# Category-conditioned linear layer with capacity-limited top-1 mixture-of-experts feed-forward

A Trainium2 kernel in raw Bass, and a series of changes to it. Each change is traced through the code, then its result is given.

The kernel multiplies 4096 tokens of width 512 by the condition matrix of their batch (4 batches, 8 chunks of 512 tokens, 32 tiles of 128), routes each token to one of 8 experts with 512 places each, and runs the experts' two-layer network on gathered rows. The condition and expert products use a HI part made by ScalarE and a LO part made by VectorE, and three partial products are summed in PSUM. SP loads x from chunk 1 on (ScalarE's queue loads chunk 0), condition matrices and expert weights into the four `stage` slots and further x buffers; Pool stores `h_rows` except the last chunk, which SP stores, gathers expert rows and scatters the output. The lists `M_TURN`, `ROUTE`, `SPLIT_X`, `SPLIT_W` and their like place side work at steps of a loop over the 32 tiles. Every engine runs its own in-order stream, and only counted semaphores order the engines and the DMAs against each other.

## The inputs

The reference program's inputs, by name, type and shape:

~~~text
x: float32 [4, 1024, 512]
itok_B_0_63: int32 [4]
L0_cond_W: float32 [64, 512, 512]
L0_cond_b: float32 [64, 512]
L0_ffn_Wr: float32 [512, 8]
L0_ffn_W1: float32 [8, 512, 2048]
L0_ffn_W2: float32 [8, 2048, 512]
~~~

## The kernel

This version passes the check below. Parts that the changes do not touch are left out, as marked.

~~~python
import concourse.bass as bass
from concourse import mybir
from contextlib import ExitStack
def moe_kernel(nc, x, x_t, cat, cond_w, cond_wt, cond_b, cond_br, w_r, w_1, w_2, out, h_rows):
    f32, f32r = mybir.dt.float32, mybir.dt.float32r
    bf16, f16, u32 = mybir.dt.bfloat16, mybir.dt.float16, mybir.dt.uint32
    ALU = mybir.AluOpType
    ACTF = mybir.ActivationFunctionType
    AX = mybir.AxisListType
    P = 128
    TOKENS, D = x.shape
    E = w_r.shape[1]
    F = w_1.shape[2]
    CATS = cond_w.shape[0]
    BATCH = cat.shape[1]
    CAP = TOKENS // E
    DK = D // P
    CH = 512
    TPC = CH // P
    NCH = TOKENS // CH
    NT = TOKENS // P
    CPB = NCH // BATCH
    SB = CAP // P
    FT = F // P
    QF = CH // P
    QN = F // CH
    HB = 2 * QF
    HI, LO = 0, 1
    TPB = TPC * CPB
    G = 32
    M_TURN = [4, 9, 14, 19]
    M_SUM = [5, 10, 15, 20]
    ROUTE = [6, 7, 11, 12, 16, 17, 21, 22]
    CHOOSE = [8, 13, 18, 23]
    PLACE = [9, 14, 19, 25]
    FILL = [11, 16, 21, 27]
    SPLIT_X = [None, None] + [(TPC * (c - 1), TPC * (c - 1) + 1) for c in range(2, NCH)]
    SPLIT_W = [None] + [tuple(2 * TPC * b - n for n in (3, 3, 2, 1)) for b in range(1, BATCH)]
    KEEP_FIRST, KEEP_GATHER, KEEP_BLOCK = 14, 20, 2
    SPLIT_W1 = [NT - 8, NT - 5]
    TURN = {2 * QF - 1: (0, 1), 3 * QF - 1: (2, 3)}
    Q = 6
    SKIP = 2 * TOKENS
    G = 32
    NG = CAP // G
    NQ = P // G
    ctx = ExitStack()
    with ctx:
        def sb(name, shape, dt):
            return ctx.enter_context(nc.sbuf_tensor(name, shape, dt))
        def sem(name):
            return ctx.enter_context(nc.semaphore(name))
        stage = sb("stage", [P, 4, DK, CH], f32)
        with nc.sbuf_tensor("x_more", [P, 2, DK, CH], f32) as x_more:
# ... lines 55 to 60 left out
        rows = sb("rows", [P, 2, TPC, D], f32)
        b_rows = sb("b_rows", [P, BATCH, D], f32)
        select = sb("select", [P, TPB, CAP], bf16)
        logits_t = sb("logits_t", [P, CPB, P], f32)
        m_rows = sb("m_rows", [P, P], f32)
        ident = sb("ident", [P, P], f32)
        iota_c = sb("iota_c", [P, CAP], f16)
        before = sb("before", [P, P], bf16)
        ones = sb("ones", [P, P], bf16)
        wr32 = sb("wr32", [P, DK, G], f32)
        m32 = sb("m32", [P, 2, DK, G], f32)
        b_col = sb("b_col", [P, BATCH, DK], f32)
        cat_sb = sb("cat_sb", [1, BATCH], mybir.dt.int32)
        bias_g = sb("bias_g", [P, 2], f32)
        zeros = sb("zeros", [P, CH], bf16)
        first_e = sb("first_e", [P, TPB, E], f32)
        top = sb("top", [P, TPB], f32)
        diff = sb("diff", [P, TPB, E], f32)
        score = sb("score", [P, TPB, E], f32)
        best = sb("best", [P, TPB], f32)
        onehot = sb("onehot", [P, TPB, E], bf16)
        count = sb("count", [P, 2, E], bf16)
        added = sb("added", [P, E], f32)
# ... lines 84 to 88 left out
        packed = sb("packed", [P, TPB, E, Q], bf16)
        ranks = sb("ranks", [P, TPB, E], f32)
        place_all = sb("place_all", [P, NT], f32)
        drop_f = sb("drop_f", [P, NT], f32)
        drop_all = sb("drop_all", [P, NT], u32)
        table = sb("table", [P, SB, E, Q], f32)
        tok_f = sb("tok_f", [P, E, SB], f32)
        hole = sb("hole", [P, E, SB], f32)
        tok_all = sb("tok_all", [P, E, SB], u32)
        put_all = sb("put_all", [P, E, SB], u32)
        p_low = sb("p_low", [P, E, SB], f32)
        part = sb("part", [P, 1], f32)
        spread_w = sb("spread_w", [P, NQ, NQ, G], f32)
        idx_all = sb("idx_all", [P, E, NG], u32)
        p_all = sb("p_all", [P, E, SB], f32)
        p_cur = sb("p_cur", [P, SB], f32)
        y_ps = ctx.enter_context(nc.psum_tensor("y_ps", [P, SB, D], f32))
        acc_ps = ctx.enter_context(nc.psum_tensor("acc_ps", [P, 2, CH], f32))
        tp_ps = ctx.enter_context(nc.psum_tensor("tp_ps", [P, 2, CH], f32))
        cond_ps = [acc_ps[:, 0, :], acc_ps[:, 1, :], tp_ps[:, 1, :]]
        def cond_bank(n):
            return y_ps[:, 3, :] if n == TPC - 1 else cond_ps[n if n < TPC else (n - TPC) % 3]
        table_ps = y_ps[:, 0, 0:SB * E * Q].rearrange("p (s n) -> p s n", s=SB)
        turned_ps = y_ps[:, 1, 0:CPB * P].rearrange("p (c n) -> p c n", c=CPB)
        tok_ps = y_ps[:, 1, 0:CPB * P].rearrange("p (t g) -> p t g", t=TPB)[:, :, 0:E]
        rank_ps = y_ps[:, 2, 0:TPB * E]
        idx_ps = y_ps[:, 1, 0:NQ * E * SB].rearrange("p (q e s) -> p q e s", q=NQ, e=E)
        m_ps = y_ps[:, 3, 0:P]
        bias_ps = y_ps[:, 3, P:P + 1]
        turn_ps = tp_ps[:, 0, 0:P]
        s_cat = sem("cat_loaded")
        s_const = sem("small_loaded")
        s_wr0 = sem("wr_zeroed")
        s_brow = [sem(f"bias_rows{b}_loaded") for b in range(BATCH)]
        s_x0 = [sem(f"first_xt_block{k}") for k in range(DK)]
        s_w0 = [sem(f"first_cond_block{k}") for k in range(DK)]
        s_stage = [sem(f"stage{n}_full") for n in range(4)]
        s_xin = [s_stage[2], s_stage[3], sem("xt_in2_full"), sem("xt_in3_full")]
        s_mask = sem("masks_made")
        s_turn = sem("m_turned")
        s_turnc = sem("m_turned_copied")
        s_m = sem("m_product_done")
# ... lines 131 to 171 left out
        A_LOADS = [BATCH, BATCH - 1, 1, 2]
# ... lines 173 to 181 left out
        def _(sp):
            def load_w1(e, q, slot):
                sp.dma_start(stage[:, slot, :, :],
                             w1_v[:, bass.ds(e, 1), :, q * CH:(q + 1) * CH].rearrange("p o k f -> p (o k) f")
                             ).then_inc(s_stage[slot], 16)
            def load_w2(n, slot):
                sp.dma_start(stage[:, 2 + slot, :, :],
                             w2_v[:, bass.ds(n, 1), :, :].rearrange("p o k d -> p (o k) d")
                             ).then_inc(s_stage[2 + slot], 16)
            sp.dma_start(cat_sb[0:1, :], cat).then_inc(s_cat, 16)
            sp.wait_ge(s_cat, 16)
            def load_cat(b):
                return sp.value_load(cat_sb[0:1, b:b + 1], min_val=0, max_val=CATS - 1)
            cats = [load_cat(0)]
            def cond_view(b):
                return cond_w[bass.ds(cats[b], 1), :, :].rearrange("o (k p) h -> p (o k) h", p=P)
            for k in range(DK):
                sp.dma_start(stage[:, 1, k, :], cond_view(0)[:, k, :]).then_inc(s_w0[k], 16)
            def load_cond_wt(b):
                sp.dma_start(stage[:, 0, :, :], cond_wt[bass.ds(cats[b], 1), :, :].rearrange(
                    "o (p k) d -> p (o k) d", p=P)).then_inc(s_stage[0], 16)
            def load_xt(c):
                sp.dma_start(x_in[c % 4], xt_v[:, :, c * CH:(c + 1) * CH]).then_inc(s_xin[c % 4], 16)
            def load_bias_rows(b):
                sp.dma_start(b_rows[:, b, :], cond_br[bass.ds(cats[b], 1), :].to_broadcast([P, D])
                             ).then_inc(s_brow[b], 16)
            load_xt(1)
            load_bias_rows(0)
            load_cond_wt(0)
            cats += [load_cat(b) for b in range(1, BATCH)]
            sp.wait_ge(s_wr0, 1)
            sp.dma_start(wr32[:, :, 0:E], w_r.rearrange("(p k) e -> p k e", p=P)).then_inc(s_const, 16)
            for b in range(BATCH):
                sp.dma_start(b_col[:, b, :], cond_b[bass.ds(cats[b], 1), :].rearrange("o (p k) -> p (o k)", p=P)
                             ).then_inc(s_const, 16)
            def load_next_xt(c):
                sp.wait_ge(s_xlo, DK + 2 * (c - 4))
                sp.wait_ge(s_lt, c - 3)
                load_xt(c)
            load_xt(2)
            sp.wait_ge(s_wlo, DK)
            sp.dma_start(stage[:, 1, :, :], cond_view(1)).then_inc(s_stage[1], 16)
            load_xt(3)
            sp.wait_ge(s_turn, 1)
            load_cond_wt(1)
            load_bias_rows(1)
            for b in range(2, BATCH):
                load_next_xt(CPB * b)
                load_next_xt(CPB * b + 1)
                sp.wait_ge(s_turn, b)
                load_cond_wt(b)
                sp.wait_ge(s_wlo, DK * b)
                sp.dma_start(stage[:, 1, :, :], cond_view(b)).then_inc(s_stage[1], 16)
                load_bias_rows(b)
            sp.wait_ge(s_xlo, DK + 2 * (NCH - 4))
            sp.wait_ge(s_lt, NCH - 3)
            load_w2(0, 0)
            sp.wait_ge(s_turn, BATCH)
            load_w1(0, 0, 0)
            sp.wait_ge(s_wlo, DK * BATCH)
            load_w1(0, 1, 1)
            sp.wait_ge(s_xlo, DK + 2 * (NCH - 3))
            sp.wait_ge(s_lt, NCH - 2)
            load_w2(1, 1)
            for t in range(TPC):
                sp.wait_ge(s_accf, TPC * (NCH - 1) + t + 1)
                sp.dma_start(h_v[:, NCH - 1, t, :], rows[:, (NCH - 1) % 2, t, :]).then_inc(s_hlast, 16)
            def load_x_rows(e):
                sp.dma_start(b_rows[:, :, :], x_v[:, bass.ds(e, 1), :, :].rearrange("p o t d -> p (o t) d")
                             ).then_inc(s_xrow, 16)
            def load_later(e, q):
                later = q + 2
                sp.wait_ge(s_w1lo, e * (2 * QN) + 2 * (q + 1))
                load_w1(e + later // QN, later % QN, q % 2)
                sp.wait_ge(s_w2lo, e * (2 * QN) + 2 * (q + 1))
                load_w2(e * QN + later, q % 2)
            for s in range(SB):
                sp.wait_ge(s_hg[s], 16)
            with sp.Fori(0, E - 1) as e:
                for q in range(QN):
                    load_later(e, q)
                    if q == 1:
                        sp.wait_ge(s_xfree, e + 1)
                        load_x_rows(e)
            for q in range(QN - 2):
                load_later(E - 1, q)
            sp.wait_ge(s_xfree, E)
# ... lines 269 to 272 left out
        def _(pool):
            nc.gpsimd.memset(ones[:, :], 1.0).then_inc(s_mask, 1)
            nc.gpsimd.memset(zeros[:, :], 0.0).then_inc(s_mask, 1)
            nc.gpsimd.memset(wr32[:, :, :], 0.0).then_inc(s_wr0, 1)
            nc.gpsimd.memset(m32[:, :, :, :], 0.0).then_inc(s_wr0, 1)
            nc.gpsimd.memset(ident[:, :], 0.0).then_inc(s_mask, 1)
            nc.gpsimd.memset(before[:, :], 1.0).then_inc(s_mask, 1)
            nc.gpsimd.memset(payload[:, :, :], 1.0).then_inc(s_mask, 1)
            nc.gpsimd.memset(count[:, 0, :], 0.0).then_inc(s_mask, 1)
            pool.wait_ge(s_mask, 6)
            nc.gpsimd.affine_select(out=ident[:, :], in_=ident[:, :], compare_op=ALU.not_equal, fill=1.0,
                                    base=0, pattern=[[-1, P]], channel_multiplier=1).then_inc(s_mask, 1)
# ... lines 285 to 292 left out
            nc.gpsimd.iota(payload[:, :, 1], pattern=[[0, NT]], base=0, channel_multiplier=1,
                           allow_small_or_imprecise_dtypes=True).then_inc(s_mask, 1)
            pool.wait_ge(s_mask, 12)
            nc.gpsimd.tensor_copy(spread_w[:, :, :, :], ident[:, :].rearrange("p (q g) -> p q g", q=NQ)
                                  .unsqueeze(2).to_broadcast([P, NQ, NQ, G])).then_inc(s_mask, 1)
            for c in range(NCH - 1):
                pool.wait_ge(s_accf, TPC * (c + 1))
                pool.dma_start(h_v[:, c, :, :], rows[:, c % 2, :, :]).then_inc(s_hst[c % 2], 16)
            def gather(which, source, e, done):
                for s in range(SB):
                    pool.indirect_dma_start(
                        out=rows[:, which, s, :], out_offset=None, in_=source,
                        in_offset=bass.IndirectOffsetOnAxis(ap=tok_all[:, e, s:s + 1], axis=0),
                        bounds_check=TOKENS - 1, oob_is_err=False).then_inc(done[s], 16)
            def gather_quarters(e):
                for t in range(NG):
                    pool.indirect_dma_start(
                        out=h_quart[:, t * P:(t + 1) * P], out_offset=None, in_=h_parts,
                        in_offset=bass.IndirectOffsetOnAxis(ap=idx_all[:, e, t:t + 1], axis=0),
                        bounds_check=NQ * TOKENS - 1, oob_is_err=False).then_inc(s_hq, 16)
            pool.wait_ge(s_idx, 1)
            pool.wait_ge(s_hst[0], 16 * (NCH // 2))
            pool.wait_ge(s_hst[1], 16 * (NCH // 2 - 1))
            pool.wait_ge(s_hlast, 16 * TPC)
            pool.sem_inc(s_xfree, 1)
            gather(0, h_rows, 0, s_hg)
            pool.wait_ge(s_tp, DK)
            pool.wait_ge(s_quart, 1)
            gather_quarters(1)
            gather(1, x, 0, [s_xg] * SB)
            for e in range(E):
                pool.wait_ge(s_hq, 16 * NG * min(e + 1, E - 1))
                pool.sem_inc(s_rows, 1)
                if e + 2 < E:
                    pool.wait_ge(s_tp, DK * (e + 2))
                    gather_quarters(e + 2)
                pool.wait_ge(s_xrow, 16 * (e + 1))
                for t in range(BATCH):
                    pool.indirect_dma_start(
                        out=out, out_offset=bass.IndirectOffsetOnAxis(ap=drop_all[:, BATCH * e + t:BATCH * e + t + 1],
                                                                      axis=0),
                        in_=b_rows[:, t, :], in_offset=None,
                        bounds_check=TOKENS - 1, oob_is_err=False).then_inc(s_drop, 16)
                for s in range(SB):
                    pool.wait_ge(s_y, SB * e + s + 2)
                    pool.indirect_dma_start(
                        out=out, out_offset=bass.IndirectOffsetOnAxis(ap=put_all[:, e, s:s + 1], axis=0),
                        in_=rows[:, 1, s, :], in_offset=None,
                        bounds_check=TOKENS - 1, oob_is_err=False).then_inc(s_put, 16)
                pool.wait_ge(s_put, 16 * SB * (e + 1))
                pool.wait_ge(s_drop, 16 * BATCH * (e + 1))
                pool.sem_inc(s_xfree, 1)
                if e + 1 < E:
                    gather(1, x, e + 1, [s_xg] * SB)
        @block.scalar
        def _(act):
            def split_xt(c, h):
                act.wait_ge(s_xin[c % 4], 16 * (c // 4 + (c % 4 > 0)))
                if c >= 4:
                    act.wait_ge(s_acc, TPC * (c - 3))
                ks = slice(2 * h, 2 * h + 2)
                nc.scalar.activation(xts[:, c % 4, HI, ks, :], x_in[c % 4][:, ks, :], ACTF.Copy
                                     ).then_inc(s_xhi, 1)
            def split_first(k):
                act.wait_ge(s_x0[k], 16)
                nc.scalar.activation(xts[:, 0, HI, k, :], stage[:, 2, k, :], ACTF.Copy).then_inc(s_xhi, 1)
            def split_cond(b, k):
                if b == 0:
                    act.wait_ge(s_w0[k], 16)
                else:
                    act.wait_ge(s_stage[1], 16 * b)
                if b >= 2:
                    act.wait_ge(s_acc, TPC * CPB * (b - 1))
                nc.scalar.activation(w2s[:, b % 2, HI, k, :], stage[:, 1, k, :], ACTF.Copy
                                     ).then_inc(s_whi, 1)
            def copy_turned(b):
                act.wait_ge(s_turn, b + 1)
                if b >= 1:
                    act.wait_ge(s_m, b)
                nc.scalar.activation(m_rows[:, :], turn_ps, ACTF.Copy).then_inc(s_turnc, 1)
            def copy_logits(c):
                act.wait_ge(s_mcopy, c // CPB + 1)
                act.wait_ge(s_lt, c + 1)
                nc.scalar.activation(logits_t[:, c % 2, :], turn_ps, ACTF.Identity,
                                     bias=bias_g[:, (c // CPB) % 2:(c // CPB) % 2 + 1]).then_inc(s_ltc, 1)
            def exps(b):
                act.wait_ge(s_diff, b + 1)
                nc.scalar.activation(expo[:, :, :], diff[:, :, :], ACTF.Exp).then_inc(s_exp, 1)
            def split_w1(half, stage_count, slot):
                act.wait_ge(s_stage[slot], stage_count)
                ks = slice(2 * half, 2 * half + 2)
                nc.scalar.activation(w1s[slot][:, HI, ks, :], stage[:, slot, ks, :], ACTF.Copy
                                     ).then_inc(s_w1hi, 1)
            def split_w2(half, stage_count, slot):
                act.wait_ge(s_stage[2 + slot], stage_count)
                ks = slice(2 * half, 2 * half + 2)
                nc.scalar.activation(w2s[:, slot, HI, ks, :], stage[:, 2 + slot, ks, :], ACTF.Copy
                                     ).then_inc(s_w2hi, 1)
            for k in range(DK):
                act.dma_start(stage[:, 2, k, :], xt_v[:, k, 0:CH]).then_inc(s_x0[k], 16)
            for k, w in ((0, None), (1, 0), (2, 1), (3, 2), (None, 3)):
                if k is not None:
                    split_first(k)
                if w is not None:
                    split_cond(0, w)
            for h in range(2):
                split_xt(1, h)
            for n in range(NT):
                if n in M_TURN:
                    copy_turned(M_TURN.index(n))
                if n in ROUTE:
                    copy_logits(ROUTE.index(n))
# ... lines 405 to 416 left out
            def split_xe(n, par, k, bank):
                act.wait_ge(s_tp, n + 1)
                nc.scalar.activation(xts[:, par, HI, k, :], bank, ACTF.Copy).then_inc(s_xehi, 1)
# ... lines 420 to 439 left out
        def _(dve):
            chained = [0]
            def then(ins):
                chained[0] += 1
                ins.then_inc(s_dve, 1)
                dve.wait_ge(s_dve, chained[0])
            def split_xt(c, h):
                dve.wait_ge(s_xhi, DK + 2 * (c - 1) + h + 1)
                ks = slice(2 * h, 2 * h + 2)
                nc.vector.tensor_tensor(xts[:, c % 4, LO, ks, :], x_in[c % 4][:, ks, :],
                                        xts[:, c % 4, HI, ks, :].bitcast(f32), ALU.subtract).then_inc(s_xlo, 1)
            def split_first(k):
                dve.wait_ge(s_xhi, k + 1)
                nc.vector.tensor_tensor(xts[:, 0, LO, k, :], stage[:, 2, k, :],
                                        xts[:, 0, HI, k, :].bitcast(f32), ALU.subtract).then_inc(s_xlo, 1)
            def split_cond(b, k):
                dve.wait_ge(s_whi, DK * b + k + 1)
                nc.vector.tensor_tensor(w2s[:, b % 2, LO, k, :], stage[:, 1, k, :],
                                        w2s[:, b % 2, HI, k, :].bitcast(f32), ALU.subtract).then_inc(s_wlo, 1)
            def copy_m(b):
                dve.wait_ge(s_m, b + 1)
                if b >= 2:
                    dve.wait_ge(s_ltc, CPB * (b - 1))
                nc.vector.tensor_copy(m32[:, b % 2, :, :].rearrange("p k g -> p (k g)"), m_ps)
                nc.vector.tensor_copy(bias_g[:, b % 2:b % 2 + 1], bias_ps).then_inc(s_mcopy, 1)
            def store_h(c, t):
                n = TPC * c + t
                if t == 0 and c >= 2:
                    dve.wait_ge(s_hst[c % 2], 16 * (c // 2))
                dve.wait_ge(s_acc, n + 1)
                if n % (TPC * CPB) == 0:
                    dve.wait_ge(s_brow[c // CPB], 16)
                nc.vector.tensor_tensor(rows[:, c % 2, t, :], cond_bank(n), b_rows[:, c // CPB, :],
                                        ALU.add).then_inc(s_accf, 1)
            def wide(v):
                return v.unsqueeze(2).to_broadcast([P, TPB, E])
# ... lines 476 to 495 left out
            def place(b):
# ... lines 497 to 514 left out
                for t in range(TPB):
                    last = nc.vector.tensor_scalar(select[:, t, :], iota_c[:, :], place_all[:, TPB * b + t:TPB * b + t + 1], None,
                                                   ALU.is_equal)
                last.then_inc(s_sel, 1)
            def split_w1(half, count, slot):
                dve.wait_ge(s_w1hi, count)
                ks = slice(2 * half, 2 * half + 2)
                nc.vector.tensor_tensor(w1s[slot][:, LO, ks, :], stage[:, slot, ks, :],
                                        w1s[slot][:, HI, ks, :].bitcast(f32), ALU.subtract).then_inc(s_w1lo, 1)
            def split_w2(half, count, slot):
                dve.wait_ge(s_w2hi, count)
                ks = slice(2 * half, 2 * half + 2)
                nc.vector.tensor_tensor(w2s[:, slot, LO, ks, :], stage[:, 2 + slot, ks, :],
                                        w2s[:, slot, HI, ks, :].bitcast(f32), ALU.subtract).then_inc(s_w2lo, 1)
            def make_tables():
                by_e = "p s e -> p e s"
                dve.wait_ge(s_tab, BATCH)
                then(nc.vector.tensor_copy(table[:, :, :, :].rearrange("p s e q -> p s (e q)"),
                                           table_ps))
                then(nc.vector.scalar_tensor_tensor(tok_f[:, :, :], table[:, :, :, 0].rearrange(by_e), float(P),
                                                    table[:, :, :, 1].rearrange(by_e), ALU.mult, ALU.add))
                then(nc.vector.tensor_copy(tok_all[:, :, :], tok_f[:, :, :]))
                then(nc.vector.scalar_tensor_tensor(drop_f[:, :], payload[:, :, 0], float(P), payload[:, :, 1],
                                                    ALU.mult, ALU.add))
                then(nc.vector.tensor_scalar(place_all[:, :], place_all[:, :], float(CAP), float(SKIP),
                                             ALU.is_lt, ALU.mult))
                then(nc.vector.tensor_tensor(drop_f[:, :], drop_f[:, :], place_all[:, :], ALU.add))
                then(nc.vector.tensor_copy(drop_all[:, :], drop_f[:, :]))
                then(nc.vector.tensor_scalar(hole[:, :, :], table[:, :, :, 2].rearrange(by_e), -float(SKIP),
                                             float(SKIP), ALU.mult, ALU.add))
                then(nc.vector.tensor_tensor(put_all[:, :, :], tok_f[:, :, :], hole[:, :, :], ALU.add))
                then(nc.vector.tensor_tensor(p_low[:, :, :], table[:, :, :, 4].rearrange(by_e),
                                             table[:, :, :, 5].rearrange(by_e), ALU.add))
                nc.vector.tensor_tensor(p_all[:, :, :], table[:, :, :, 3].rearrange(by_e), p_low[:, :, :],
                                        ALU.add).then_inc(s_idx, 1)
            for a in range(NQ):
                last = nc.vector.memset(part[a * G:(a + 1) * G, :], float(a))
# ... lines 552 to 580 left out
            def split_xe(n, par, k, bank):
                dve.wait_ge(s_xehi, n + 1)
                nc.vector.tensor_tensor(xts[:, par, LO, k, :], bank,
                                        xts[:, par, HI, k, :].bitcast(f32), ALU.subtract).then_inc(s_xelo, 1)
            dve.wait_ge(s_spread, 1)
            nc.vector.tensor_scalar(idx_all[:, :, :].rearrange("p e (s q) -> p q e s", q=NQ), idx_ps, float(NQ),
                                    part[:, 0:1], ALU.mult, ALU.add).then_inc(s_quart, 1)
            for k in range(DK):
                split_xe(k, 0, k, y_ps[:, k, :])
# ... lines 590 to 592 left out
            def transpose_chunk(k):
                nc.vector.transpose(tp_ps[:, k % 2, :].rearrange("p (t j) -> p t j", j=G), h_blocks[:, k, :, :]
                                    ).then_inc(s_tp, 1)
            with dve.Fori(0, E // 2) as pair:
                for par in range(2):
# ... lines 598 to 622 left out
                    for s in range(SB):
                        dve.wait_ge(s_f2, e * SB + s + 1)
                        nc.vector.scalar_tensor_tensor(rows[:, 1, s, :], y_ps[:, s, :], p_cur[:, s:s + 1],
                                                       rows[:, 1, s, :], ALU.mult, ALU.add).then_inc(s_y, 1)
        @block.tensor
        def _(pe):
            PARTS = ((HI, HI), (HI, LO), (LO, HI))
            def m_turn(b):
                pe.wait_ge(s_stage[0], 16 * (b + 1))
                if b == 0:
                    pe.wait_ge(s_const, 16 * (BATCH + 1))
                    pe.wait_ge(s_wr0, 2)
                    pe.wait_ge(s_accf, TPC)
                else:
                    pe.wait_ge(s_ltc, CPB * b)
                    pe.wait_ge(s_mcopy, b)
                for k in range(DK):
                    for g in range(NQ):
                        nc.tensor.matmul(turn_ps[g * G:(g + 1) * G, :], wr32[:, k, :],
                                         stage[:, 0, k, g * P:(g + 1) * P], start=(k == 0), stop=(k == DK - 1))
                for k in range(DK):
                    for g in range(NQ):
                        last = nc.tensor.matmul(bias_ps[g * G:(g + 1) * G, :], wr32[:, k, :], b_col[:, b, k:k + 1],
                                                start=(k == 0), stop=(k == DK - 1))
                last.then_inc(s_turn, 1)
            def m_sum(b):
                pe.wait_ge(s_turnc, b + 1)
                nc.tensor.transpose(m_ps, m_rows[:, :], ident[:, :]).then_inc(s_m, 1)
            def route(c):
                pe.wait_ge(s_mcopy, c // CPB + 1)
                if c >= 1:
                    pe.wait_ge(s_xin[c % 4], 16 * (c // 4 + (c % 4 > 0)))
                if c % CPB:
                    pe.wait_ge(s_ltc, c)
                for k in range(DK):
                    for g in range(NQ):
                        last = nc.tensor.matmul(turn_ps[g * G:(g + 1) * G, :], m32[:, (c // CPB) % 2, k, :],
                                                x_in[c % 4][:, k, g * P:(g + 1) * P],
                                                start=(k == 0), stop=(k == DK - 1))
                last.then_inc(s_lt, 1)
            def by_token(b):
                pe.wait_ge(s_ltc, CPB * (b + 1))
                if b >= 1:
                    pe.wait_ge(s_oh, b)
                for c in range(CPB):
                    last = nc.tensor.transpose(turned_ps[:, c, :], logits_t[:, c, :], ident[:, :])
                last.then_inc(s_lg, 1)
            def rank_of(b):
                pe.wait_ge(s_oh, b + 1)
# ... lines 672 to 680 left out
                nc.tensor.matmul(rank_ps, ones[:, :],
                                 count[:, b % 2, :].unsqueeze(1).to_broadcast([P, TPB, E]),
                                 start=False, stop=True).then_inc(s_rank, 1)
            def fill_table(b):
                pe.wait_ge(s_sel, b + 1)
                for t in range(TPB):
                    for s in range(SB):
                        last = nc.tensor.matmul(table_ps[:, s, :], select[:, t, s * P:(s + 1) * P],
                                                packed[:, t, :, :].rearrange("p e q -> p (e q)"),
                                                start=False, stop=(b, t, s) == (BATCH - 1, TPB - 1, SB - 1))
                last.then_inc(s_tab, 1)
            def open_table():
                nc.tensor.matmul(table_ps.rearrange("p s n -> p (s n)"), ones[:, :], zeros[:, 0:SB * E * Q],
                                 start=True, stop=False)
            def first_tiles():
# ... lines 696 to 709 left out
                for t in range(TPC):
                    for a, w in PARTS:
                        last = nc.tensor.matmul(cond_bank(t), xts[:, 0, a, DK - 1, t * P:(t + 1) * P],
                                                w2s[:, 0, w, DK - 1, :], start=False, stop=(a, w) == (LO, HI))
                    last.then_inc(s_acc, 1)
            def cond_tile(c, t):
                n = TPC * c + t
                if t == 0:
                    pe.wait_ge(s_xlo, DK + 2 * c)
                    pe.wait_ge(s_wlo, DK * (c // CPB + 1))
                pe.wait_ge(s_accf, n - 3 if n < TPC + 3 else n - 2)
                for k in range(DK):
                    for a, w in PARTS:
                        last = nc.tensor.matmul(cond_bank(n), xts[:, c % 4, a, k, t * P:(t + 1) * P],
                                                w2s[:, (c // CPB) % 2, w, k, :],
                                                start=(k == 0 and (a, w) == (HI, HI)),
                                                stop=(k == DK - 1 and (a, w) == (LO, HI)))
                last.then_inc(s_acc, 1)
            def keep_warm(times):
                for _ in range(times):
                    nc.tensor.matmul(acc_ps[:, 1, :], ones[:, :], zeros[:, :], start=True, stop=True)
# ... lines 731 to 749 left out
            def transpose_block(bank, s, k):
                return nc.tensor.transpose(bank[:, s * P:(s + 1) * P], rows[:, 0, s, :].rearrange(
                    "p (r b) -> p b r", b=DK)[:, k, :], ident[:, :])
            def spread(q):
                return nc.tensor.matmul(idx_ps[:, q, :, :].rearrange("p e s -> p (e s)"),
                                        spread_w[:, q, :, :].rearrange("p a g -> p (a g)"),
                                        tok_f[:, :, :].rearrange("p e s -> p (e s)"), start=True, stop=True)
            pe.wait_ge(s_idx, 1)
            for q in range(NQ):
                last = spread(q)
            last.then_inc(s_spread, 1)
            pe.wait_ge(s_accf, NT)
            keep_warm(KEEP_GATHER)
            pe.wait_ge(s_quart, 1)
            for s in range(SB):
                pe.wait_ge(s_hg[s], 16)
                for k in range(DK):
                    last = transpose_block(y_ps[:, k, :], s, k)
                    if s == SB - 1:
                        last.then_inc(s_tp, 1)
                if s < SB - 1:
                    keep_warm(KEEP_BLOCK)
            with pe.Fori(0, E // 2) as pair:
                for par in range(2):
                    def second(q):
                        pe.wait_ge(s_w2lo, pair * (4 * QN) + 2 * (par * QN + q + 1))
                        if q == 0:
                            pe.wait_ge(s_y, pair * (2 * SB) + par * SB + 1)
                        pe.wait_ge(s_accf, NT + pair * (2 * FT) + par * FT + QF * (q + 1))
                        for s in range(SB):
                            for jj in range(QF):
                                j = q * QF + jj
                                for a, w in PARTS:
                                    last = nc.tensor.matmul(y_ps[:, s, :], hts[:, j % HB, a, s * P:(s + 1) * P],
                                                            w2s[:, q % 2, w, jj, :],
                                                            start=(j == 0 and (a, w) == (HI, HI)),
                                                            stop=(j == FT - 1 and (a, w) == (LO, HI)))
                            if q == QN - 1:
                                last.then_inc(s_f2, 1)
                    for j in range(FT):
                        slot, jj = (j // QF) % 2, j % QF
# ... lines 791 to 794 left out
                        for k in range(DK):
                            if j == 0:
                                pe.wait_ge(s_xelo, pair * (2 * DK) + par * DK + k + 1)
                            for w, a in PARTS:
                                last = nc.tensor.matmul(acc_ps[:, j % 2, :], w1s[slot][:, w, k, jj * P:(jj + 1) * P],
                                                        xts[:, par, a, k, :],
                                                        start=(k == 0 and (w, a) == (HI, HI)),
                                                        stop=(k == DK - 1 and (w, a) == (LO, HI)))
                        last.then_inc(s_acc, 1)
                        if jj == QF - 1 and j // QF >= 1:
                            second(j // QF - 1)
                    second(QN - 1)
def kernel(**inputs):
# ... lines 808 to 810 left out
    def blocks_last(a):
        a = np.asarray(a)
        return np.swapaxes(a.reshape(*a.shape[:-1], -1, 128), -1, -2).reshape(a.shape)
# ... lines 814 to 829 left out
    args = [nc.dram_tensor(n, a.shape, mybir.dt.from_np(a.dtype), kind="ExternalInput").ap()
            for n, a in arrays.items()]
    out = nc.dram_tensor("out", x.shape, mybir.dt.float32, kind="ExternalOutput").ap()
    h_rows = nc.dram_tensor("h_rows", x.shape, mybir.dt.float32).ap()
# ... lines 834 to 837 left out
~~~

## The check

Each version is built for the chip and then run in the instruction-level simulator with its race detector on. The run must end, and the outputs must be finite and agree with the reference within bounds. A version can fail by a data race (a PSUM bank conflict among them), a semaphore race, a deadlock, NaN or inf, wrong values, a read of memory that it has not written, or a refusal by the build. The simulator fills memory that was never written with NaN and refuses most reads of bytes that still belong to an earlier tile.

## Change 1, to the kernel above

~~~diff
--- before.py
+++ after.py
@@ -34,8 +34,8 @@
     CHOOSE = [8, 13, 18, 23]
     PLACE = [9, 14, 19, 25]
     FILL = [11, 16, 21, 27]
-    SPLIT_X = [None, None] + [(TPC * (c - 1), TPC * (c - 1) + 1) for c in range(2, NCH)]
-    SPLIT_W = [None] + [tuple(2 * TPC * b - n for n in (3, 3, 2, 1)) for b in range(1, BATCH)]
+    SPLIT_X = [None, None, (3, 4), (6, 7), (10, 11), (15, 16), (20, 21), (22, 24)]
+    SPLIT_W = [None, (4, 4, 5, 5), (10, 11, 12, 12), (16, 17, 17, 20)]
     KEEP_FIRST, KEEP_GATHER, KEEP_BLOCK = 14, 20, 2
     SPLIT_W1 = [NT - 8, NT - 5]
     TURN = {2 * QF - 1: (0, 1), 3 * QF - 1: (2, 3)}
@@ -71,7 +71,7 @@
         m32 = sb("m32", [P, 2, DK, G], f32)
         b_col = sb("b_col", [P, BATCH, DK], f32)
         cat_sb = sb("cat_sb", [1, BATCH], mybir.dt.int32)
-        bias_g = sb("bias_g", [P, 2], f32)
+        bias_g = sb("bias_g", [P, BATCH], f32)
         zeros = sb("zeros", [P, CH], bf16)
         first_e = sb("first_e", [P, TPB, E], f32)
         top = sb("top", [P, TPB], f32)
@@ -114,7 +114,7 @@
         rank_ps = y_ps[:, 2, 0:TPB * E]
         idx_ps = y_ps[:, 1, 0:NQ * E * SB].rearrange("p (q e s) -> p q e s", q=NQ, e=E)
         m_ps = y_ps[:, 3, 0:P]
-        bias_ps = y_ps[:, 3, P:P + 1]
+        bias_ps = y_ps[:, 3, P:P + BATCH]
         turn_ps = tp_ps[:, 0, 0:P]
         s_cat = sem("cat_loaded")
         s_const = sem("small_loaded")
@@ -196,6 +196,8 @@
             def cond_view(b):
                 return cond_w[bass.ds(cats[b], 1), :, :].rearrange("o (k p) h -> p (o k) h", p=P)
             for k in range(DK):
+                if k >= DK // 2:
+                    sp.dma_start(stage[:, 2, k, :], xt_v[:, k, 0:CH]).then_inc(s_x0[k], 16)
                 sp.dma_start(stage[:, 1, k, :], cond_view(0)[:, k, :]).then_inc(s_w0[k], 16)
             def load_cond_wt(b):
                 sp.dma_start(stage[:, 0, :, :], cond_wt[bass.ds(cats[b], 1), :, :].rearrange(
@@ -225,14 +227,20 @@
             sp.wait_ge(s_turn, 1)
             load_cond_wt(1)
             load_bias_rows(1)
-            for b in range(2, BATCH):
-                load_next_xt(CPB * b)
-                load_next_xt(CPB * b + 1)
-                sp.wait_ge(s_turn, b)
-                load_cond_wt(b)
+            def load_cond(b):
                 sp.wait_ge(s_wlo, DK * b)
                 sp.dma_start(stage[:, 1, :, :], cond_view(b)).then_inc(s_stage[1], 16)
                 load_bias_rows(b)
+            load_next_xt(4)
+            load_cond(2)
+            load_next_xt(5)
+            sp.wait_ge(s_turn, 2)
+            load_cond_wt(2)
+            load_next_xt(6)
+            load_next_xt(7)
+            load_cond(3)
+            sp.wait_ge(s_turn, 3)
+            load_cond_wt(3)
             sp.wait_ge(s_xlo, DK + 2 * (NCH - 4))
             sp.wait_ge(s_lt, NCH - 3)
             load_w2(0, 0)
@@ -374,7 +382,7 @@
                 act.wait_ge(s_mcopy, c // CPB + 1)
                 act.wait_ge(s_lt, c + 1)
                 nc.scalar.activation(logits_t[:, c % 2, :], turn_ps, ACTF.Identity,
-                                     bias=bias_g[:, (c // CPB) % 2:(c // CPB) % 2 + 1]).then_inc(s_ltc, 1)
+                                     bias=bias_g[:, c // CPB:c // CPB + 1]).then_inc(s_ltc, 1)
             def exps(b):
                 act.wait_ge(s_diff, b + 1)
                 nc.scalar.activation(expo[:, :, :], diff[:, :, :], ACTF.Exp).then_inc(s_exp, 1)
@@ -388,7 +396,7 @@
                 ks = slice(2 * half, 2 * half + 2)
                 nc.scalar.activation(w2s[:, slot, HI, ks, :], stage[:, 2 + slot, ks, :], ACTF.Copy
                                      ).then_inc(s_w2hi, 1)
-            for k in range(DK):
+            for k in range(DK // 2):
                 act.dma_start(stage[:, 2, k, :], xt_v[:, k, 0:CH]).then_inc(s_x0[k], 16)
             for k, w in ((0, None), (1, 0), (2, 1), (3, 2), (None, 3)):
                 if k is not None:
@@ -460,8 +468,9 @@
                 dve.wait_ge(s_m, b + 1)
                 if b >= 2:
                     dve.wait_ge(s_ltc, CPB * (b - 1))
-                nc.vector.tensor_copy(m32[:, b % 2, :, :].rearrange("p k g -> p (k g)"), m_ps)
-                nc.vector.tensor_copy(bias_g[:, b % 2:b % 2 + 1], bias_ps).then_inc(s_mcopy, 1)
+                if b == 0:
+                    nc.vector.tensor_copy(bias_g[:, :], bias_ps)
+                nc.vector.tensor_copy(m32[:, b % 2, :, :].rearrange("p k g -> p (k g)"), m_ps).then_inc(s_mcopy, 1)
             def store_h(c, t):
                 n = TPC * c + t
                 if t == 0 and c >= 2:
@@ -636,14 +645,15 @@
                 else:
                     pe.wait_ge(s_ltc, CPB * b)
                     pe.wait_ge(s_mcopy, b)
+                if b == 0:
+                    for k in range(DK):
+                        for g in range(NQ):
+                            nc.tensor.matmul(bias_ps[g * G:(g + 1) * G, :], wr32[:, k, :], b_col[:, :, k],
+                                             start=(k == 0), stop=(k == DK - 1))
                 for k in range(DK):
                     for g in range(NQ):
-                        nc.tensor.matmul(turn_ps[g * G:(g + 1) * G, :], wr32[:, k, :],
-                                         stage[:, 0, k, g * P:(g + 1) * P], start=(k == 0), stop=(k == DK - 1))
-                for k in range(DK):
-                    for g in range(NQ):
-                        last = nc.tensor.matmul(bias_ps[g * G:(g + 1) * G, :], wr32[:, k, :], b_col[:, b, k:k + 1],
-                                                start=(k == 0), stop=(k == DK - 1))
+                        last = nc.tensor.matmul(turn_ps[g * G:(g + 1) * G, :], wr32[:, k, :],
+                                                stage[:, 0, k, g * P:(g + 1) * P], start=(k == 0), stop=(k == DK - 1))
                 last.then_inc(s_turn, 1)
             def m_sum(b):
                 pe.wait_ge(s_turnc, b + 1)
~~~

The change computes the router bias of all batches in one pass into a `BATCH`-wide `bias_g`, shares the first x loads between two queues, and reorders the later SP loads and the split positions. Two things are to be checked: whether every SP wait in the new load order can be met by work that does not need a later SP load, and whether `bias_ps` stays intact until `copy_m(0)` copies it.

The lists place work at steps of the `NT` loop. `load_next_xt(4)` needs `s_lt` 1, step 6; until then the splits use chunks 2 and 3 and condition 1, all issued earlier. `load_cond(2)` needs `s_wlo` 8, steps 4 and 5. `s_lt` 2 falls at step 7 and `s_turn` 2 at step 9. `s_lt` 3 and 4 and `s_wlo` 12 fall at steps 11 and 12, which use chunk 4 and condition 2, issued earlier. `s_turn` 3, step 14, uses `load_cond_wt(2)`. `s_xlo` 12 and `s_lt` 5 lie by step 16, with chunk 5 and condition 3 issued. No wait needs a later SP load.

`m_turn(0)` waits `pe.wait_ge(s_accf, TPC)`, so tile 3 has left `y_ps` bank 3, then fills `bias_ps`, columns 128 to 131. `m_sum(0)` writes columns 0 to 127; the Trainium skill, "PSUM — Partial Sum Buffer", says a starting write clears bits elsewhere in the bank, not data. `copy_m(0)` waits for `s_m` 1, and later batches never write `bias_ps`. The `bias_g` copy precedes, on VectorE's FIFO queue, the `m32` copy that raises `s_mcopy`.

Verdict: it passes the check.

Result: the version passed the check.

## Change 2, on top of change 1

~~~diff
--- before.py
+++ after.py
@@ -34,8 +34,8 @@
     CHOOSE = [8, 13, 18, 23]
     PLACE = [9, 14, 19, 25]
     FILL = [11, 16, 21, 27]
-    SPLIT_X = [None, None, (3, 4), (6, 7), (10, 11), (15, 16), (20, 21), (22, 24)]
-    SPLIT_W = [None, (4, 4, 5, 5), (10, 11, 12, 12), (16, 17, 17, 20)]
+    SPLIT_X = [None, None] + [(TPC * (c - 1), TPC * (c - 1) + 1) for c in range(2, NCH)]
+    SPLIT_W = [None] + [tuple(2 * TPC * b - n for n in (3, 3, 2, 1)) for b in range(1, BATCH)]
     KEEP_FIRST, KEEP_GATHER, KEEP_BLOCK = 14, 20, 2
     SPLIT_W1 = [NT - 8, NT - 5]
     TURN = {2 * QF - 1: (0, 1), 3 * QF - 1: (2, 3)}
~~~

The change restores the formula-based `SPLIT_X` and `SPLIT_W` and keeps the reordered SP loads. Two things are to be checked: whether the `s_xlo`, `s_wlo`, `s_lt` and `s_turn` waits on SP can all be met with the splits at these positions, and whether each x chunk and condition matrix is split before the first `cond_tile` that needs it without a circular wait.

The formulas put chunks 2 to 7 at steps (4, 5), (8, 9), (12, 13), (16, 17), (20, 21), (24, 25) and conditions 1 to 3 at steps 5 to 7, 13 to 15 and 21 to 23. `load_next_xt(4)` needs `s_lt` 1, step 6, and `load_cond(2)` needs `s_wlo` 8, step 7; both rest on chunk 2 and condition 1. `s_turn` 2, `s_lt` 3 and `s_lt` 4 fall at steps 9, 11 and 12, which use at most chunk 4, issued before them. `load_cond(3)` needs `s_wlo` 12, step 15: chunk 4, condition 2 and `load_cond_wt(2)` stand earlier on SP. `s_lt` 5 at step 16, `s_turn` 4 at step 19 and `s_wlo` 16 at step 23 use chunks 5 and 6, condition 3 and `load_cond_wt(3)`, all issued earlier.

`cond_tile(c, 0)` runs at step 4c, its last split at 4c - 3; condition b is first used at step 8b, its last split at 8b - 1. The reuse waits point backwards: `split_xt` asks `s_acc` for 4(c - 3) tiles and `split_cond` for 8(b - 1), all from earlier steps. No circle forms.

Verdict: it passes the check.

Result: the version passed the check.

## Change 3, to the kernel above

~~~diff
--- before.py
+++ after.py
@@ -36,7 +36,7 @@
     FILL = [11, 16, 21, 27]
     SPLIT_X = [None, None] + [(TPC * (c - 1), TPC * (c - 1) + 1) for c in range(2, NCH)]
     SPLIT_W = [None] + [tuple(2 * TPC * b - n for n in (3, 3, 2, 1)) for b in range(1, BATCH)]
-    KEEP_FIRST, KEEP_GATHER, KEEP_BLOCK = 14, 20, 2
+    KEEP_FIRST, KEEP_GATHER, KEEP_BLOCK, KEEP_SPLIT = 14, 25, 3, 5
     SPLIT_W1 = [NT - 8, NT - 5]
     TURN = {2 * QF - 1: (0, 1), 3 * QF - 1: (2, 3)}
     Q = 6
@@ -95,6 +95,8 @@
         tok_f = sb("tok_f", [P, E, SB], f32)
         hole = sb("hole", [P, E, SB], f32)
         tok_all = sb("tok_all", [P, E, SB], u32)
+        tok_late = sb("tok_late", [P, SB], u32)
+        late_f = sb("late_f", [P, SB], f32)
         put_all = sb("put_all", [P, E, SB], u32)
         p_low = sb("p_low", [P, E, SB], f32)
         part = sb("part", [P, 1], f32)
@@ -256,7 +258,7 @@
                 sp.wait_ge(s_w2lo, e * (2 * QN) + 2 * (q + 1))
                 load_w2(e * QN + later, q % 2)
             for s in range(SB):
-                sp.wait_ge(s_hg[s], 16)
+                sp.wait_ge(s_hg[s], 32)
             with sp.Fori(0, E - 1) as e:
                 for q in range(QN):
                     load_later(e, q)
@@ -313,9 +315,18 @@
             pool.wait_ge(s_idx, 1)
             pool.wait_ge(s_hst[0], 16 * (NCH // 2))
             pool.wait_ge(s_hst[1], 16 * (NCH // 2 - 1))
+            def gather_first(index, tokens):
+                for s in range(SB):
+                    pool.indirect_dma_start(
+                        out=rows[:, 0, s, :], out_offset=None, in_=h_rows[0:tokens, :],
+                        in_offset=bass.IndirectOffsetOnAxis(ap=index[:, s:s + 1], axis=0),
+                        bounds_check=tokens - 1, oob_is_err=False).then_inc(s_hg[s], 16)
+            gather_first(tok_all[:, 0, :], TOKENS - CH)
             pool.wait_ge(s_hlast, 16 * TPC)
+            for s in range(SB):
+                pool.wait_ge(s_hg[s], 16)
+            gather_first(tok_late, TOKENS)
             pool.sem_inc(s_xfree, 1)
-            gather(0, h_rows, 0, s_hg)
             pool.wait_ge(s_tp, DK)
             pool.wait_ge(s_quart, 1)
             gather_quarters(1)
@@ -534,6 +545,9 @@
                 then(nc.vector.scalar_tensor_tensor(tok_f[:, :, :], table[:, :, :, 0].rearrange(by_e), float(P),
                                                     table[:, :, :, 1].rearrange(by_e), ALU.mult, ALU.add))
                 then(nc.vector.tensor_copy(tok_all[:, :, :], tok_f[:, :, :]))
+                then(nc.vector.tensor_scalar(late_f[:, :], tok_f[:, 0, :], float(TOKENS - CH), float(SKIP),
+                                             ALU.is_lt, ALU.mult))
+                then(nc.vector.tensor_tensor(tok_late[:, :], tok_f[:, 0, :], late_f[:, :], ALU.add))
                 then(nc.vector.scalar_tensor_tensor(drop_f[:, :], payload[:, :, 0], float(P), payload[:, :, 1],
                                                     ALU.mult, ALU.add))
                 then(nc.vector.tensor_scalar(place_all[:, :], place_all[:, :], float(CAP), float(SKIP),
@@ -762,13 +776,12 @@
             keep_warm(KEEP_GATHER)
             pe.wait_ge(s_quart, 1)
             for s in range(SB):
-                pe.wait_ge(s_hg[s], 16)
+                pe.wait_ge(s_hg[s], 32)
                 for k in range(DK):
                     last = transpose_block(y_ps[:, k, :], s, k)
                     if s == SB - 1:
                         last.then_inc(s_tp, 1)
-                if s < SB - 1:
-                    keep_warm(KEEP_BLOCK)
+                keep_warm(KEEP_BLOCK if s < SB - 1 else KEEP_SPLIT)
             with pe.Fori(0, E // 2) as pair:
                 for par in range(2):
                     def second(q):
~~~

The change splits the first gather into one over `h_rows[0:TOKENS - CH]` and, after the last stores, one through `tok_late`, with `s_hg[s]` waits at 32. Two things are to be checked: whether the two index lists and their bounds together fill every row of `rows[:, 0, s, :]` once, and whether the first gather is ordered against the `h_rows` stores and against the second gather.

`TOKENS - CH` is 3584. The first pass uses `tok_all[:, 0, :]` with bound 3583, so it fetches tokens 0 to 3583 and skips the rest under `oob_is_err=False`. `tok_late` adds `SKIP`, 8192, to every token below 3584, which puts it past bound 4095, and leaves the others unchanged. Each place is fetched by exactly one pass; an empty place has token 0 and belongs to the first. Both lists are complete before `s_idx` is raised.

Pool waits for `s_hst[0]` 64 and `s_hst[1]` 48, the stores of chunks 0, 2, 4, 6 and 1, 3, 5. So `h_rows[0:3584]` has landed, and chunk 6 has been read out of `rows[:, 0]`. Chunk 7, stored by SP from `rows[:, 1]`, touches neither that source range nor that destination. Before the second pass Pool waits for `s_hlast` 64 and for 16 on each `s_hg[s]`, which orders both passes' writes. The second pass brings each `s_hg[s]` to 32, and SP and the tensor engine wait for exactly that.

Verdict: it passes the check.

Result: the version passed the check.

## Change 4, on top of change 1

~~~diff
--- before.py
+++ after.py
@@ -36,7 +36,7 @@
     FILL = [11, 16, 21, 27]
     SPLIT_X = [None, None, (3, 4), (6, 7), (10, 11), (15, 16), (20, 21), (22, 24)]
     SPLIT_W = [None, (4, 4, 5, 5), (10, 11, 12, 12), (16, 17, 17, 20)]
-    KEEP_FIRST, KEEP_GATHER, KEEP_BLOCK = 14, 20, 2
+    KEEP_FIRST, KEEP_GATHER, KEEP_BLOCK, KEEP_SPLIT = 14, 25, 3, 5
     SPLIT_W1 = [NT - 8, NT - 5]
     TURN = {2 * QF - 1: (0, 1), 3 * QF - 1: (2, 3)}
     Q = 6
@@ -95,6 +95,8 @@
         tok_f = sb("tok_f", [P, E, SB], f32)
         hole = sb("hole", [P, E, SB], f32)
         tok_all = sb("tok_all", [P, E, SB], u32)
+        tok_late = sb("tok_late", [P, SB], u32)
+        late_f = sb("late_f", [P, SB], f32)
         put_all = sb("put_all", [P, E, SB], u32)
         p_low = sb("p_low", [P, E, SB], f32)
         part = sb("part", [P, 1], f32)
@@ -264,7 +266,7 @@
                 sp.wait_ge(s_w2lo, e * (2 * QN) + 2 * (q + 1))
                 load_w2(e * QN + later, q % 2)
             for s in range(SB):
-                sp.wait_ge(s_hg[s], 16)
+                sp.wait_ge(s_hg[s], 32)
             with sp.Fori(0, E - 1) as e:
                 for q in range(QN):
                     load_later(e, q)
@@ -321,9 +323,16 @@
             pool.wait_ge(s_idx, 1)
             pool.wait_ge(s_hst[0], 16 * (NCH // 2))
             pool.wait_ge(s_hst[1], 16 * (NCH // 2 - 1))
+            def gather_first(index, tokens):
+                for s in range(SB):
+                    pool.indirect_dma_start(
+                        out=rows[:, 0, s, :], out_offset=None, in_=h_rows,
+                        in_offset=bass.IndirectOffsetOnAxis(ap=index[:, s:s + 1], axis=0),
+                        bounds_check=tokens - 1, oob_is_err=False).then_inc(s_hg[s], 16)
+            gather_first(tok_all[:, 0, :], TOKENS - CH)
             pool.wait_ge(s_hlast, 16 * TPC)
+            gather_first(tok_late, TOKENS)
             pool.sem_inc(s_xfree, 1)
-            gather(0, h_rows, 0, s_hg)
             pool.wait_ge(s_tp, DK)
             pool.wait_ge(s_quart, 1)
             gather_quarters(1)
@@ -543,6 +552,9 @@
                 then(nc.vector.scalar_tensor_tensor(tok_f[:, :, :], table[:, :, :, 0].rearrange(by_e), float(P),
                                                     table[:, :, :, 1].rearrange(by_e), ALU.mult, ALU.add))
                 then(nc.vector.tensor_copy(tok_all[:, :, :], tok_f[:, :, :]))
+                then(nc.vector.tensor_scalar(late_f[:, :], tok_f[:, 0, :], float(TOKENS - CH), float(SKIP),
+                                             ALU.is_lt, ALU.mult))
+                then(nc.vector.tensor_tensor(tok_late[:, :], tok_f[:, 0, :], late_f[:, :], ALU.add))
                 then(nc.vector.scalar_tensor_tensor(drop_f[:, :], payload[:, :, 0], float(P), payload[:, :, 1],
                                                     ALU.mult, ALU.add))
                 then(nc.vector.tensor_scalar(place_all[:, :], place_all[:, :], float(CAP), float(SKIP),
@@ -772,13 +784,12 @@
             keep_warm(KEEP_GATHER)
             pe.wait_ge(s_quart, 1)
             for s in range(SB):
-                pe.wait_ge(s_hg[s], 16)
+                pe.wait_ge(s_hg[s], 32)
                 for k in range(DK):
                     last = transpose_block(y_ps[:, k, :], s, k)
                     if s == SB - 1:
                         last.then_inc(s_tp, 1)
-                if s < SB - 1:
-                    keep_warm(KEEP_BLOCK)
+                keep_warm(KEEP_BLOCK if s < SB - 1 else KEEP_SPLIT)
             with pe.Fori(0, E // 2) as pair:
                 for par in range(2):
                     def second(q):
~~~

The change gathers expert 0's rows in two passes from the full `h_rows`, the first before the `s_hlast` wait and the second through `tok_late` after it. Two things are to be checked: whether the first pass's access to `h_rows` is free of conflict with the last chunk's stores, and whether the two passes' writes to `rows[:, 0, s, :]` are ordered against each other.

The first pass names all of `h_rows` as its source, but its bound is `tokens - 1`, 3583. Pool has waited for `s_hst[0]` 64 and `s_hst[1]` 48, so chunks 0 to 6, tokens 0 to 3583, are stored. SP's last stores write chunk 7, from token 3584 on. No row that the first pass fetches is still being written.

Both passes write `rows[:, 0, s, :]` for the same four values of `s`. Between them stands only `pool.wait_ge(s_hlast, 16 * TPC)`, which counts SP's stores; nothing waits for the first pass on `s_hg[s]`. The Trainium skill, "DMA: Bandwidth & Descriptors", says descriptors on one ring start in order but may finish their writes in another, so issuing both from Pool gives no order. For s = 0 the second write is issued with `s_hg[0]` not awaited at all: a write against a write on `rows`, a data race.

The index lists are complementary, so the rows that the two passes fetch are disjoint, and the readers wait for the full 32; but both DMAs name the whole of `rows[:, 0, s, :]` as destination, and the detector judges that.

Verdict: it fails with a data race.

Result: the version failed with a data race.

~~~text
RaceCondition: Single-core race (core 0)
WRITE(rows) without proper synchronization with prior op WRITE(rows) that updates h_gathered0 to 16, but this WRITE only waited on h_gathered0 >= 0. Both are SDMA packets (numbered per (queue, engine) ring, over the whole run, in the order their producers registered them): prior is packets on SWDGE queue 0 (qPoolDynamic) engines 0,1,2,3,4,5,6,7,8,9,10,11,12,13,14,15 (#7 on engine 0); current is packets on SWDGE queue 0 (qPoolDynamic) engines 0,1,2,3,4,5,6,7,8,9,10,11,12,13,14,15 (#11 on engine 0): same ring (engine 0), but no packet from #7 up to (not including) #11 carries DMB or WB, and a bi [cut]
[cut]
~~~

## Change 5, on top of change 3

~~~diff
--- before.py
+++ after.py
@@ -258,7 +258,7 @@
                 sp.wait_ge(s_w2lo, e * (2 * QN) + 2 * (q + 1))
                 load_w2(e * QN + later, q % 2)
             for s in range(SB):
-                sp.wait_ge(s_hg[s], 32)
+                sp.wait_ge(s_hg[s], 16)
             with sp.Fori(0, E - 1) as e:
                 for q in range(QN):
                     load_later(e, q)
~~~

The change lowers SP's wait on each `s_hg[s]` before its expert loop from 32 to 16. Two things are to be checked: whether `s_hg[s]` at 16 can only mean that the first `gather_first` has landed, and whether every buffer that SP writes after this wait is protected from its earlier readers and writers without the second `gather_first` having landed.

Pool issues `gather_first(tok_all[:, 0, :], TOKENS - CH)`, which adds 16 to each `s_hg[s]`. It then runs `pool.wait_ge(s_hg[s], 16)` for all four `s` before it issues `gather_first(tok_late, TOKENS)`. No increment of the second pass can exist until every semaphore already stands at 16. The value 16 is therefore made of the first pass's 16 alone and means that this pass has landed.

After the wait SP writes `stage` slots in `load_later` and `b_rows` in `load_x_rows`. The second pass reads `h_rows` and `tok_late` and writes `rows[:, 0, s, :]`, none of which SP writes after this wait. Each `stage` load has its own wait on `s_w1lo` or `s_w2lo`: for e = 0, q = 0 that is 2, both halves of the slice in that slot split. `load_x_rows(0)` waits for `s_xfree` 1, which Pool raises after `s_hlast` 64; SP issued the last of those stores after `s_accf` reached 32, so `store_h` has finished with `b_rows`. The consumer of `rows[:, 0]`, the tensor engine, keeps its own wait for 32.

Verdict: it passes the check.

Result: the version passed the check.

## Change 6, on top of change 1

~~~diff
--- before.py
+++ after.py
@@ -231,16 +231,6 @@
                 sp.wait_ge(s_wlo, DK * b)
                 sp.dma_start(stage[:, 1, :, :], cond_view(b)).then_inc(s_stage[1], 16)
                 load_bias_rows(b)
-            load_next_xt(4)
-            load_cond(2)
-            load_next_xt(5)
-            sp.wait_ge(s_turn, 2)
-            load_cond_wt(2)
-            load_next_xt(6)
-            load_next_xt(7)
-            load_cond(3)
-            sp.wait_ge(s_turn, 3)
-            load_cond_wt(3)
             sp.wait_ge(s_xlo, DK + 2 * (NCH - 4))
             sp.wait_ge(s_lt, NCH - 3)
             load_w2(0, 0)
~~~

The change removes SP's calls that load x chunks 4 to 7 and the condition matrices, transposed matrices and bias rows of batches 2 and 3. Two things are to be checked: whether the waits on `s_xin`, `s_stage` and `s_brow` for those chunks and batches still have DMAs that satisfy them, and whether `s_xlo` and `s_lt` reach the counts SP awaits before `load_w2(0, 0)`.

`split_xt(4, h)` waits `act.wait_ge(s_xin[c % 4], 16 * (c // 4 + (c % 4 > 0)))`, which is `s_stage[2]` at 16. Chunk 0 arrived under `s_x0`, so `load_xt(4)` would have given that count. With its call gone, the next increment of `s_stage[2]` is `load_w2(0, 0)`. Condition 2 lacks its load too: `s_stage[1]` holds 16 from `cond_view(1)` against a wait for 32. `s_brow[2]` and `s_brow[3]` are never raised.

SP stands in front of `load_w2(0, 0)` at `sp.wait_ge(s_xlo, DK + 2 * (NCH - 4))`, a count of 12. Chunk 0 gives 4 and chunks 1 to 3 give 2 each, so `s_xlo` stops at 10. Number 11 needs VectorE's `split_xt(4, 0)`, which waits for `s_xhi` 11; that needs ScalarE's split of chunk 4, which waits for `s_stage[2]`, which needs SP. The circle is closed.

Both missing splits begin at step 10, so ScalarE never reaches `copy_logits(2)` at step 11. `s_ltc` stays at 2, and the tensor engine parks in `route(3)`, which wants 3. The missing bias rows would matter only from tile 16.

Verdict: it deadlocks.

Result: the version deadlocked.

~~~text
DeadlockException: Deadlock detected!
simulate(): machine quiescent with 45 timeline(s) still parked — deadlock:
  core 0 I-1085: parked on SemWait { wait: SyncWait { sync_type: semaphore, id: 117, ant_name: Some("stage2_full"), wait_mode: sem_ge_imm, wait_value: Some(16), wait_reg: None }, receive_overhead_ns: 4 }
  core 0 I-149: parked on SemWait { wait: SyncWait { sync_type: semaphore, id: 127, ant_name: Some("xt_lo_done"), wait_mode: sem_ge_imm, wait_value: Some(12), wait_reg: None }, receive_overhead_ns: 0 }
  core 0 I-1543: parked on SemWait { wait: SyncWait { sync_type: semaphore, id: 126, ant_name: Some("xt_hi_done"), wait_mode: sem_ge_imm, wait_value: Some(11), wait_reg: None }, receive_overhead_ns: 7 }
[cut]
~~~

## Change 7, on top of change 1

~~~diff
--- before.py
+++ after.py
@@ -382,7 +382,7 @@
                 act.wait_ge(s_mcopy, c // CPB + 1)
                 act.wait_ge(s_lt, c + 1)
                 nc.scalar.activation(logits_t[:, c % 2, :], turn_ps, ACTF.Identity,
-                                     bias=bias_g[:, c // CPB:c // CPB + 1]).then_inc(s_ltc, 1)
+                                     bias=bias_g[:, (c // CPB) % 2:(c // CPB) % 2 + 1]).then_inc(s_ltc, 1)
             def exps(b):
                 act.wait_ge(s_diff, b + 1)
                 nc.scalar.activation(expo[:, :, :], diff[:, :, :], ACTF.Exp).then_inc(s_exp, 1)
~~~

The change makes `copy_logits` pick its bias column from `bias_g` by `(c // CPB) % 2` in place of `c // CPB`. Two things are to be checked: whether the column that `copy_logits` reads for each chunk holds the bias of that chunk's batch, and whether the `s_mcopy` wait orders that read after the write of `bias_g` in `copy_m`.

In the version it starts from, `bias_g` is `[P, BATCH]`. `m_turn(0)` multiplies `b_col[:, :, k]`, all four batches at once, and `copy_m(0)` copies `bias_ps` into `bias_g[:, :]` under `if b == 0:`. Column b holds the router bias of batch b, made from `cond_b` at `cats[b]`, and no later `copy_m` rewrites a column. `CPB` is 2, so chunks 0 to 7 belong to batches 0, 0, 1, 1, 2, 2, 3, 3. The index `(c // CPB) % 2` gives columns 0, 0, 1, 1, 0, 0, 1, 1. Chunks 4 and 5 take batch 0's bias, and chunks 6 and 7 take batch 1's.

The order is sound: `copy_logits` waits for `s_mcopy` of at least 1, and the `bias_g` copy stands in front of the `m32` copy that raises it, on VectorE's FIFO queue. The read is late enough but takes the wrong column.

`logits_t` feeds the expert choice and its weight, so tokens 2048 to 4095 are routed with the biases of other batches. `store_h` still adds the right `b_rows`, yet the wrong experts and weights put the output outside the bound.

Verdict: it gives wrong values.

Result: the version gave wrong values.

~~~text
output 0 (4, 1024, 512): relative error 3.373e-02 (under 2e-2 is asked for); farthest at (3, 288, 199): 0.4803723990917206 for 0.9933344125747681
~~~
